# Pairwise products of embedding row sums feeding a three-layer MLP

A Trainium2 kernel in raw Bass, and a series of changes to it. Each change is traced through the code, then its result is given.

The kernel sums each embedding row over its 64 values, looks up the sums for 39 fields and 512 samples, multiplies them pairwise, and feeds the 741 products with 16 dense inputs through three layers. For the 29 small tables the row sums in `row_sums` are split into three bfloat16 parts and looked up by matmuls with one-hot matrices that the scalar engine builds; rows of the 10 large tables are gathered by indirect DMA and then summed. The tensor engine transposes the parts through `turn_ps` (the last time through bank 0 of `pair_ps`), selects the left and right factors of each pair into the two banks of `pair_ps`, and accumulates layer 1 in `h1_ps` over eight `STEPS`. The vector engine sums, splits, masks and multiplies, while the scalar engine copies transposed parts and left factors out of PSUM. Every engine has its own instruction stream, and counting semaphores such as `dve_steps`, `z_ready` and `left_copied` order their instructions.

## The inputs

The reference program's inputs, by name, type and shape:

~~~text
dense_ctx: float32 [512, 16]
ids: int32 [512, 39]
tbl_0: float32 [1250, 64]
tbl_1: float32 [12500, 64]
tbl_2: float32 [1250, 64]
tbl_3: float32 [1250, 64]
tbl_4: float32 [1000, 64]
tbl_5: float32 [1000, 64]
tbl_6: float32 [125000, 64]
tbl_7: float32 [12500, 64]
tbl_8: float32 [1250, 64]
tbl_9: float32 [125000, 64]
tbl_10: float32 [1250, 64]
tbl_11: float32 [1000, 64]
tbl_12: float32 [12500, 64]
tbl_13: float32 [1000, 64]
tbl_14: float32 [1000, 64]
tbl_15: float32 [12500, 64]
tbl_16: float32 [1000, 64]
tbl_17: float32 [125000, 64]
tbl_18: float32 [1250, 64]
tbl_19: float32 [1000, 64]
tbl_20: float32 [12500, 64]
tbl_21: float32 [1250, 64]
tbl_22: float32 [1000, 64]
tbl_23: float32 [1250, 64]
tbl_24: float32 [1000, 64]
tbl_25: float32 [1250, 64]
tbl_26: float32 [1000, 64]
tbl_27: float32 [1250, 64]
tbl_28: float32 [1000, 64]
tbl_29: float32 [12500, 64]
tbl_30: float32 [1250, 64]
tbl_31: float32 [1000, 64]
tbl_32: float32 [1250, 64]
tbl_33: float32 [12500, 64]
tbl_34: float32 [1250, 64]
tbl_35: float32 [1250, 64]
tbl_36: float32 [1000, 64]
tbl_37: float32 [1000, 64]
tbl_38: float32 [1000, 64]
W_top1: float32 [757, 512]
b_top1: float32 [512]
W_top2: float32 [512, 256]
b_top2: float32 [256]
W_top3: float32 [256, 1]
~~~

## The kernel

This version passes the check below.

~~~python
from contextlib import ExitStack
import numpy as np
import concourse.bass as bass
from concourse import mybir
P = 128
BATCH, NUM_FIELDS, DIM, DENSE = 512, 39, 64, 16
HIDDEN1, HIDDEN2 = 512, 256
TILES = BATCH // P
SPLIT = 3
SET = 32
BLOCKS = {0: 10, 1: 98, 2: 10, 3: 10, 4: 8, 5: 8, 6: 977, 7: 98, 8: 10, 9: 977, 10: 10, 11: 8, 12: 98,
          13: 8, 14: 8, 15: 98, 16: 8, 17: 977, 18: 10, 19: 8, 20: 98, 21: 10, 22: 8, 23: 10, 24: 8,
          25: 10, 26: 8, 27: 10, 28: 8, 29: 98, 30: 10, 31: 8, 32: 10, 33: 98, 34: 10, 35: 10, 36: 8,
          37: 8, 38: 8}
WIDE, NARROW = 10, 8
SMALL = [f for f in range(NUM_FIELDS) if BLOCKS[f] == NARROW] + [f for f in range(NUM_FIELDS) if BLOCKS[f] == WIDE]
LARGE = [f for f in range(NUM_FIELDS) if BLOCKS[f] > WIDE]
NS, NL = len(SMALL), len(LARGE)
GROUPS = [(0, 5, NARROW), (5, 5, NARROW), (10, 5, NARROW), (15, 4, WIDE), (19, 4, WIDE), (23, 3, WIDE), (26, 3, WIDE)]
FIRST_BLOCK = [sum(n * b for _, n, b in GROUPS[:g]) for g in range(len(GROUPS) + 1)]
ALL_BLOCKS = FIRST_BLOCK[-1]
SET_START = [0, 10, 19, NS]
PLACE = {}
for _i, _f in enumerate(SMALL):
    _s = max(s for s in range(3) if SET_START[s] <= _i)
    PLACE[_f] = SET * _s + SPLIT * (_i - SET_START[_s])
for _i, _f in enumerate(LARGE):
    PLACE[_f] = SET * 3 + SPLIT * _i
CHUNK_PAIRS = [105, 128, 128, 128, 128, 124]
CHUNK_ROWS = [CHUNK_PAIRS[0] + DENSE + 1] + CHUNK_PAIRS[1:]
CHUNKS = len(CHUNK_PAIRS)
def chunks_of_pairs():
    small = {f: n for n, f in enumerate(SMALL)}
    late = [GROUPS[g][0] for g in (3, 4, 5, 6)]
    both_small, one_large = [[] for _ in range(5)], [[] for _ in range(5)]
    for i in range(NUM_FIELDS):
        for j in range(i + 1, NUM_FIELDS):
            stage = sum(max(small.get(i, -1), small.get(j, -1)) >= n for n in late)
            (both_small if i in small and j in small else one_large)[stage].append((i, j))
    middle = both_small[1] + both_small[2]
    queue = (both_small[0] + middle[:128] + one_large[0] + one_large[1] + one_large[2] + middle[128:]
             + both_small[3] + one_large[3] + both_small[4] + one_large[4])
    assert len(queue) == sum(CHUNK_PAIRS) == NUM_FIELDS * (NUM_FIELDS - 1) // 2
    return [queue[sum(CHUNK_PAIRS[:c]):sum(CHUNK_PAIRS[:c + 1])] for c in range(CHUNKS)]
QUADS = -(-NS // 2)
HALF_SUMMED, HALF_WIDTH = (1, 2), 8
STEPS = [((0,), 0, 4), ((2,), 0, 2), ((1,), 0, 4), ((3,), 0, 2), ((2, 3), 2, 3), ((4,), 0, 3), ((5,), 0, 3),
         ((2, 3, 4, 5), 3, 4)]
EARLY = 3
TURNS = [(0, 64, 0, 4), (96, 128, 0, 2), (0, 96, 0, 4), (96, 128, 2, 3), (64, 96, 0, 4), (64, 96, 0, 4),
         (96, 128, 3, 4)]
def build(nc, ids, tables, large, consts, selectors, quad_w, w1, w2, dense_t, out):
    fp32, bf16, i32 = mybir.dt.float32, mybir.dt.bfloat16, mybir.dt.int32
    ALU, ACT, AX = mybir.AluOpType, mybir.ActivationFunctionType, mybir.AxisListType
    with ExitStack() as ctx:
        def sb(name, shape, dt):
            return ctx.enter_context(nc.sbuf_tensor(name, shape, dt))
        def sem(name):
            return ctx.enter_context(nc.semaphore(name))
        n_ids = TILES * NS
        ids_sb = sb("ids_sb", [P, TILES * NL + 2 * n_ids], i32)
        gather_ids = ids_sb[:, 0:TILES * NL]
        block_ids = ids_sb[:, TILES * NL:TILES * NL + n_ids]
        flat_ids = ids_sb[:, TILES * NL + n_ids:]
        block_of = sb("block_of", [P, n_ids], i32)
        row_of = sb("row_of", [P, n_ids], i32)
        row_sq = sb("row_sq", [P, n_ids], i32)
        row_sq_digit = sb("row_sq_digit", [P, 2, n_ids], i32)
        digits = sb("digits", [P, 3, n_ids], bf16)
        query = sb("query", [3, NS * BATCH], bf16)
        quad_w_sb = sb("quad_w_sb", [3, P], bf16)
        consts_sb = sb("consts_sb", [P, 1 + WIDE + 4 + P], fp32)
        one_minus_sq = consts_sb[:, 0:1]
        block_iota = consts_sb[:, 1:1 + WIDE]
        b2_sb = consts_sb[:, 1 + WIDE:3 + WIDE]
        w3_sb = consts_sb[:, 3 + WIDE:5 + WIDE]
        ident_f = consts_sb[:, 5 + WIDE:]
        sel_sb = sb("sel_sb", [P, 2 * CHUNKS + 1, P], bf16)
        ident = sel_sb[:, 2 * CHUNKS, :]
        tables_sb = sb("tables_sb", [P, ALL_BLOCKS, DIM], fp32)
        gathered = sb("gathered", [P, TILES, NL, DIM], fp32)
        row_sums = sb("row_sums", [P, ALL_BLOCKS], fp32)
        row_rest = sb("row_rest", [P, ALL_BLOCKS], fp32)
        row_parts = sb("row_parts", [P, SPLIT * ALL_BLOCKS], bf16)
        large_sums = sb("large_sums", [P, TILES, NL], fp32)
        large_rest = sb("large_rest", [P, TILES, NL], fp32)
        onehot = sb("onehot", [P, NS, BATCH], bf16)
        mask = sb("mask", [P, TILES * ALL_BLOCKS], bf16)
        masked = sb("masked", [P, 2, 512], fp32)
        parts = sb("parts", [P, TILES, P], bf16)
        parts_t = sb("parts_t", [P, BATCH], bf16)
        zeros = sb("zeros", [P, 512], bf16)
        left = sb("left", [P, 2, 512], fp32)
        z = sb("z", [P, CHUNKS, BATCH], fp32)
        w1_sb = sb("w1_sb", [P, CHUNKS, HIDDEN1], fp32)
        w2_sb = sb("w2_sb", [P, HIDDEN1 // P, HIDDEN2], fp32)
        h1 = sb("h1", [P, HIDDEN1 // P, BATCH], fp32)
        h2 = sb("h2", [P, HIDDEN2 // P, BATCH], fp32)
        warm = sb("warm", [P, 1], fp32)
        y = sb("y", [1, BATCH], fp32)
        h1_ps = ctx.enter_context(nc.psum_tensor("h1_ps", [P, HIDDEN1 // P, 512], fp32))
        pair_ps = ctx.enter_context(nc.psum_tensor("pair_ps", [P, 2, 512], fp32))
        look_ps = ctx.enter_context(nc.psum_tensor("look_ps", [P, 512], fp32))
        turn_ps = ctx.enter_context(nc.psum_tensor("turn_ps", [P, 512], fp32))
        turn_bf = [ps.bitcast(bf16) for ps in [turn_ps[:, :]] * (len(TURNS) - 1) + [pair_ps[:, 0, :]]]
        def half_ps(g):
            return pair_ps[:, g % 2, 0:2 * GROUPS[g][2] * HALF_WIDTH].rearrange("p (c w) -> p c w", w=HALF_WIDTH)
        def quad_banks(u):
            return h1_ps[:, 2 * (u % 2):2 * (u % 2) + 2, :]
        h2_ps = [look_ps, turn_ps]
        y_ps = pair_ps[0:1, 1, :]
        ids_loaded = sem("ids_loaded")
        consts_loaded = sem("consts_loaded")
        quad_w_loaded = sem("quad_w_loaded")
        sel_loaded = sem("sel_loaded")
        tables_loaded = [[sem(f"tables_loaded_{g}_{half}") for half in range(2)] for g in range(len(GROUPS))]
        w1_loaded = [sem(f"w1_loaded_{n}") for n in range(4)]
        w2_loaded = sem("w2_loaded")
        dense_loaded = sem("dense_loaded")
        query_loaded = sem("query_loaded")
        rows_gathered = [sem(f"rows_gathered_{t}") for t in range(TILES)]
        out_stored = sem("out_stored")
        warmup_ready = sem("warmup_ready")
        zeros_set = sem("zeros_set")
        dve_steps = sem("dve_steps")
        digits_ready = sem("digits_ready")
        quads_ready = sem("quads_ready")
        half_summed = sem("half_summed")
        rows_summed = sem("rows_summed")
        onehots_ready = sem("onehots_ready")
        row_parts_ready = sem("row_parts_ready")
        lookups_ready = sem("lookups_ready")
        lookups_masked = sem("lookups_masked")
        small_parts_ready = sem("small_parts_ready")
        large_parts_ready = sem("large_parts_ready")
        turned = sem("turned")
        parts_t_ready = sem("parts_t_ready")
        pairs_selected = sem("pairs_selected")
        left_copied = sem("left_copied")
        z_ready = sem("z_ready")
        layer1_done = sem("layer1_done")
        h1_ready_act = sem("h1_ready_act")
        h1_ready_dve = sem("h1_ready_dve")
        layer2_done = sem("layer2_done")
        h2_ready_act = sem("h2_ready_act")
        h2_ready_dve = sem("h2_ready_dve")
        layer3_done = sem("layer3_done")
        y_ready = sem("y_ready")
        block = ctx.enter_context(nc.Block())
        @block.sync
        def _(sp):
            sp.dma_start(ids_sb[:, :], ids).then_inc(ids_loaded, 16)
            issued = []
            def load(dst, src, loaded):
                if len(issued) >= 2:
                    sp.wait_ge(issued[-2], 16)
                sp.dma_start(dst, src).then_inc(loaded, 16)
                issued.append(loaded)
            def load_tables(g):
                (_, count, blocks), a = GROUPS[g], FIRST_BLOCK[g]
                middle = a + count // 2 * blocks
                for n, part in enumerate((slice(a, middle), slice(middle, FIRST_BLOCK[g + 1]))):
                    load(tables_sb[:, part, :], tables[:, part, :], tables_loaded[g][n])
            def load_w1(n, first, end):
                load(w1_sb[:, first:end, :], w1[:, first:end, :], w1_loaded[n])
            load_tables(0)
            sp.wait_ge(digits_ready, 1)
            for k in range(3):
                sp.dma_start(query[k:k + 1, :].rearrange("k (p n) -> k p n", p=P), digits[:, k, :])\
                  .then_inc(query_loaded, 16)
            load_tables(1)
            load_tables(2)
            load_tables(3)
            load(sel_sb[:, :, :], selectors, sel_loaded)
            load(z[CHUNK_PAIRS[0]:CHUNK_ROWS[0], 0, :], dense_t, dense_loaded)
            load_w1(0, 0, 1)
            load_tables(4)
            load_w1(1, 1, 3)
            load_tables(5)
            load_tables(6)
            load_w1(2, 3, 4)
            load_w1(3, 4, 6)
            load(w2_sb[:, :, :], w2, w2_loaded)
            sp.wait_ge(y_ready, 2)
            sp.dma_start(out.rearrange("b a -> a b"), y[:, :]).then_inc(out_stored, 16)
            sp.wait_ge(out_stored, 16)
        @block.gpsimd
        def _(pool):
            pool.memset(zeros[:, :], 0.0).then_inc(warmup_ready, 1)
            pool.memset(parts[:, :, :], 0.0).then_inc(zeros_set, 1)
            pool.memset(parts_t[:, :], 0.0).then_inc(zeros_set, 1)
            pool.wait_ge(ids_loaded, 16)
            for t in range(TILES):
                for n in range(NL):
                    k = t * NL + n
                    pool.indirect_dma_start(
                        out=gathered[:, t, n, :], out_offset=None, in_=large[n],
                        in_offset=bass.IndirectOffsetOnAxis(ap=gather_ids[:, k:k + 1], axis=0))\
                        .then_inc(rows_gathered[t], 16)
        @block.scalar
        def _(act):
            act.dma_start(consts_sb[:, :], consts).then_inc(consts_loaded, 16)
            act.dma_start(quad_w_sb[:, :], quad_w).then_inc(quad_w_loaded, 16)
            act.wait_ge(consts_loaded, 16)
            nc.scalar.activation(warm[:, :], one_minus_sq, ACT.Relu)
            def make_onehots(first, end):
                for u in range(first, end):
                    fields = min(2, NS - 2 * u)
                    act.wait_ge(quads_ready, u + 1)
                    nc.scalar.activation(onehot[:, 2 * u:2 * u + fields, :], quad_banks(u)[:, 0:fields, :], ACT.Relu,
                                         bias=one_minus_sq).then_inc(onehots_ready, 1)
            def copy_turn(n):
                c0, c1, t0, t1 = TURNS[n]
                act.wait_ge(turned, n + 1)
                if n == 0:
                    act.wait_ge(zeros_set, 2)
                nc.scalar.activation(parts_t[c0:c1, t0 * P:t1 * P], turn_bf[n][c0:c1, t0 * P:t1 * P],
                                     ACT.Copy)\
                  .then_inc(parts_t_ready, 1)
            def copy_left(n):
                chunks, t0, t1 = STEPS[n]
                width = len(chunks) * (t1 - t0) * P
                act.wait_ge(pairs_selected, n + 1)
                if n >= 2:
                    act.wait_ge(z_ready, n - 1)
                nc.scalar.activation(left[:, n % 2, 0:width], pair_ps[:, 0, 0:width], ACT.Copy)\
                  .then_inc(left_copied, 1)
            def relu1(n, t0, t1):
                act.wait_ge(layer1_done, n + 1)
                nc.scalar.activation(h1[:, 0:2, t0 * P:t1 * P], h1_ps[:, 0:2, t0 * P:t1 * P], ACT.Relu)\
                  .then_inc(h1_ready_act, 1)
            def relu2(n, t0, t1):
                act.wait_ge(layer2_done, 2 * n + 1)
                nc.scalar.activation(h2[:, 0, t0 * P:t1 * P], h2_ps[0][:, t0 * P:t1 * P], ACT.Relu,
                                     bias=b2_sb[:, 0:1]).then_inc(h2_ready_act, 1)
            make_onehots(0, 12)
            copy_turn(0)
            make_onehots(12, 13)
            copy_left(0)
            make_onehots(13, QUADS)
            copy_turn(1)
            copy_left(1)
            copy_turn(2)
            copy_left(2)
            copy_left(3)
            copy_turn(3)
            copy_left(4)
            copy_turn(4)
            copy_left(5)
            copy_turn(5)
            copy_left(6)
            copy_turn(6)
            relu1(0, 0, EARLY)
            copy_left(7)
            relu2(0, 0, EARLY)
            relu1(1, EARLY, TILES)
            relu2(1, EARLY, TILES)
        @block.tensor
        def _(pe):
            def quads(first, end, warm=2):
                for u in range(first, end):
                    if u >= 2:
                        pe.wait_ge(onehots_ready, u - 1)
                    for f in range(2 * u, min(2 * u + 2, NS)):
                        last = nc.tensor.matmul(quad_banks(u)[:, f % 2, :], quad_w_sb[:, :],
                                                query[:, f * BATCH:(f + 1) * BATCH], start=True, stop=True)
                    last.then_inc(quads_ready, 1)
                    keep_warm(warm)
            def half_sum(g):
                b = FIRST_BLOCK[g + 1]
                a = b - 2 * GROUPS[g][2]
                pe.wait_ge(tables_loaded[g][0], 16)
                pe.wait_ge(tables_loaded[g][1], 16)
                for k in range(DIM // HALF_WIDTH):
                    last = nc.tensor.matmul(half_ps(g), ident_f,
                                            tables_sb[:, a:b, k * HALF_WIDTH:(k + 1) * HALF_WIDTH],
                                            start=(k == 0), stop=(k == DIM // HALF_WIDTH - 1))
                last.then_inc(half_summed, 1)
            def keep_warm(n, bank=turn_ps):
                for _ in range(n):
                    nc.tensor.matmul(bank[:, :], zeros[:, 0:P], zeros[:, :], start=True, stop=True)
            def lookups(g):
                first, count, blocks = GROUPS[g]
                n = SPLIT * blocks
                pe.wait_ge(row_parts_ready, g + 1)
                pe.wait_ge(onehots_ready, (first + count + 1) // 2)
                if g >= 1:
                    pe.wait_ge(lookups_masked, g)
                for t in range(TILES):
                    for f in range(count):
                        at = (t * count + f) * n
                        src = SPLIT * FIRST_BLOCK[g] + f * n
                        last = nc.tensor.matmul(look_ps[:, at:at + n], onehot[:, first + f, t * P:(t + 1) * P],
                                                row_parts[:, src:src + n], start=True, stop=True)
                last.then_inc(lookups_ready, 1)
            def turn(n):
                c0, c1, t0, t1 = TURNS[n]
                for t in range(t0, t1):
                    last = nc.tensor.transpose(turn_bf[n][c0:c1, t * P:(t + 1) * P], parts[:, t, c0:c1], ident)
                last.then_inc(turned, 1)
            def select(n):
                chunks, t0, t1 = STEPS[n]
                w = (t1 - t0) * P
                rows = {0: 64, 2: 96}.get(n, P)
                if n >= 1:
                    pe.wait_ge(z_ready, n)
                for side in range(2):
                    for i, c in enumerate(chunks):
                        last = nc.tensor.matmul(pair_ps[:, side, i * w:(i + 1) * w], sel_sb[0:rows, 2 * c + side, :],
                                                parts_t[0:rows, t0 * P:t1 * P], start=True, stop=True)
                last.then_inc(pairs_selected, 1)
            def layer1(n, between=lambda m: None):
                chunks, t0, t1 = STEPS[n]
                pe.wait_ge(z_ready, n + 1)
                for c in chunks:
                    rows = CHUNK_ROWS[c]
                    for m in range(HIDDEN1 // P):
                        last = nc.tensor.matmul(h1_ps[:, m, t0 * P:t1 * P], w1_sb[0:rows, c, m * P:(m + 1) * P],
                                                z[0:rows, c, t0 * P:t1 * P], start=(n == 0), stop=(c == CHUNKS - 1),
                                                skip_group_check=True)
                        between(m)
                if CHUNKS - 1 in chunks:
                    last.then_inc(layer1_done, 1)
            def layer2(n, t0, t1):
                pe.wait_ge(h1_ready_act, n + 1)
                for m in range(HIDDEN2 // P):
                    for k in range(HIDDEN1 // P):
                        if m == 0 and k == 2:
                            pe.wait_ge(h1_ready_dve, n + 1)
                        last = nc.tensor.matmul(h2_ps[m][:, t0 * P:t1 * P], w2_sb[:, k, m * P:(m + 1) * P],
                                                h1[:, k, t0 * P:t1 * P], start=(k == 0), stop=(k == HIDDEN1 // P - 1))
                    last.then_inc(layer2_done, 1)
            def layer3(n, t0, t1):
                for k in range(HIDDEN2 // P):
                    pe.wait_ge(h2_ready_act if k == 0 else h2_ready_dve, n + 1)
                    last = nc.tensor.matmul(y_ps[:, t0 * P:t1 * P], w3_sb[:, k:k + 1],
                                            h2[:, k, t0 * P:t1 * P], start=(k == 0), stop=(k == HIDDEN2 // P - 1))
                last.then_inc(layer3_done, 1)
            pe.wait_ge(warmup_ready, 1)
            keep_warm(20)
            pe.wait_ge(quad_w_loaded, 16)
            pe.wait_ge(query_loaded, 3 * 16)
            quads(0, 5)
            lookups(0)
            half_sum(1)
            quads(5, 8)
            lookups(1)
            half_sum(2)
            quads(8, 10)
            keep_warm(5)
            lookups(2)
            quads(10, 12)
            lookups(3)
            pe.wait_ge(sel_loaded, 16)
            pe.wait_ge(small_parts_ready, 3)
            turn(0)
            quads(12, 13, 0)
            pe.wait_ge(rows_summed, 2)
            pe.wait_ge(parts_t_ready, 1)
            select(0)
            quads(13, QUADS, 2)
            pe.wait_ge(large_parts_ready, 2)
            turn(1)
            pe.wait_ge(onehots_ready, QUADS)
            keep_warm(4, h1_ps[:, 3, :])
            pe.wait_ge(parts_t_ready, 2)
            select(1)
            pe.wait_ge(w1_loaded[0], 16)
            pe.wait_ge(dense_loaded, 16)
            layer1(0, lambda m: m == 2 and lookups(4))
            pe.wait_ge(small_parts_ready, 5)
            turn(2)
            pe.wait_ge(parts_t_ready, 3)
            select(2)
            pe.wait_ge(w1_loaded[1], 16)
            layer1(1)
            select(3)
            layer1(2)
            lookups(5)
            pe.wait_ge(large_parts_ready, 3)
            turn(3)
            pe.wait_ge(parts_t_ready, 4)
            select(4)
            pe.wait_ge(w1_loaded[2], 16)
            layer1(3)
            pe.wait_ge(small_parts_ready, 6)
            turn(4)
            pe.wait_ge(parts_t_ready, 5)
            select(5)
            layer1(4)
            lookups(6)
            pe.wait_ge(w1_loaded[3], 16)
            layer1(5)
            pe.wait_ge(small_parts_ready, 7)
            turn(5)
            pe.wait_ge(parts_t_ready, 6)
            select(6)
            keep_warm(3)
            layer1(6)
            pe.wait_ge(large_parts_ready, 4)
            turn(6)
            pe.wait_ge(parts_t_ready, 7)
            select(7)
            pe.wait_ge(w2_loaded, 16)
            layer2(0, 0, EARLY)
            layer1(7)
            layer3(0, 0, EARLY)
            layer2(1, EARLY, TILES)
            pe.wait_ge(y_ready, 1)
            layer3(1, EARLY, TILES)
        @block.vector
        def _(dve):
            chain = [0]
            def link(instruction):
                chain[0] += 1
                instruction.then_inc(dve_steps, 1)
                dve.wait_ge(dve_steps, chain[0])
            def split(total, rest, hi, mid, lo, done, between=(lambda: None, lambda: None)):
                nc.vector.tensor_copy(hi, total).then_inc(dve_steps, 1)
                chain[0] += 1
                after_hi = chain[0]
                between[0]()
                dve.wait_ge(dve_steps, after_hi)
                nc.vector.tensor_tensor(rest, total, hi, ALU.subtract).then_inc(dve_steps, 1)
                chain[0] += 1
                after_rest = chain[0]
                between[1]()
                dve.wait_ge(dve_steps, after_rest)
                link(nc.vector.tensor_copy(mid, rest))
                nc.vector.tensor_tensor(lo, rest, mid, ALU.subtract).then_inc(done, 1)
            def sum_rows(g, half):
                (_, count, blocks), a, b = GROUPS[g], FIRST_BLOCK[g], FIRST_BLOCK[g + 1]
                middle = a + count // 2 * blocks
                first, end = ((a, middle), (middle, b - 2 * blocks if g in HALF_SUMMED else b))[half]
                dve.wait_ge(tables_loaded[g][half], 16)
                nc.vector.tensor_reduce(row_sums[:, first:end], tables_sb[:, first:end, :], op=ALU.add, axis=AX.X)\
                  .then_inc(dve_steps, 1)
                chain[0] += 1
            def sum_halves(g):
                b = FIRST_BLOCK[g + 1]
                dve.wait_ge(half_summed, g)
                nc.vector.tensor_reduce(row_sums[:, b - 2 * GROUPS[g][2]:b], half_ps(g), op=ALU.add, axis=AX.X)\
                  .then_inc(rows_summed, 1)
                dve.wait_ge(rows_summed, g)
            def split_rows(g, between=(lambda: None, lambda: None)):
                _, count, blocks = GROUPS[g]
                a, b = FIRST_BLOCK[g], FIRST_BLOCK[g + 1]
                dve.wait_ge(dve_steps, chain[0])
                by_part = row_parts[:, SPLIT * a:SPLIT * b].rearrange("p (f s c) -> p f s c", s=SPLIT, c=blocks)
                split(row_sums[:, a:b].rearrange("p (f c) -> p f c", c=blocks),
                      row_rest[:, a:b].rearrange("p (f c) -> p f c", c=blocks),
                      by_part[:, :, 0, :], by_part[:, :, 1, :], by_part[:, :, 2, :], row_parts_ready, between)
            def keep_block(g):
                _, count, blocks = GROUPS[g]
                n = TILES * count
                keep = mask[:, TILES * FIRST_BLOCK[g]:TILES * FIRST_BLOCK[g + 1]].rearrange("p (n c) -> p n c", c=blocks)
                dve.wait_ge(lookups_ready, g + 1)
                nc.vector.tensor_tensor(
                    masked[:, g % 2, 0:n * SPLIT * blocks].rearrange("p (n s c) -> p n s c", s=SPLIT, c=blocks),
                    look_ps[:, 0:n * SPLIT * blocks].rearrange("p (n s c) -> p n s c", s=SPLIT, c=blocks),
                    keep.unsqueeze(2).to_broadcast([P, n, SPLIT, blocks]), ALU.mult).then_inc(lookups_masked, 1)
            def sum_blocks(g):
                first, count, blocks = GROUPS[g]
                place = PLACE[SMALL[first]]
                dve.wait_ge(lookups_masked, g + 1)
                if g in (3, 5, 6):
                    dve.wait_ge(turned, {3: 1, 5: 3, 6: 5}[g])
                with nc.allow_low_precision(reason="a sum of one bfloat16 value and zeros is exact"):
                    nc.vector.tensor_reduce(
                        parts[:, :, place:place + SPLIT * count],
                        masked[:, g % 2, 0:TILES * count * SPLIT * blocks]
                        .rearrange("p (t m c) -> p t m c", t=TILES, c=blocks),
                        op=ALU.add, axis=AX.X).then_inc(small_parts_ready, 1)
            def large_parts(t):
                dve.wait_ge(rows_gathered[t], NL * 16)
                link(nc.vector.tensor_reduce(large_sums[:, t, :], gathered[:, t, :, :], op=ALU.add, axis=AX.X))
                by_part = parts[:, t, 3 * SET:3 * SET + SPLIT * NL].rearrange("p (f s) -> p f s", s=SPLIT)
                split(large_sums[:, t, :], large_rest[:, t, :], by_part[:, :, 0], by_part[:, :, 1], by_part[:, :, 2],
                      large_parts_ready)
            def multiply_pairs(n):
                chunks, t0, t1 = STEPS[n]
                w = (t1 - t0) * P
                rows = min(CHUNK_PAIRS[c] for c in chunks) if len(chunks) == 1 else P
                cols = slice(0, len(chunks) * w)
                dve.wait_ge(left_copied, n + 1)
                nc.vector.tensor_tensor(
                    z[0:rows, chunks[0]:chunks[0] + len(chunks), t0 * P:t1 * P],
                    pair_ps[0:rows, 1, cols].rearrange("p (c w) -> p c w", w=w),
                    left[0:rows, n % 2, cols].rearrange("p (c w) -> p c w", w=w), ALU.mult).then_inc(z_ready, 1)
            def relu1(n, t0, t1):
                dve.wait_ge(layer1_done, n + 1)
                nc.vector.tensor_scalar(h1[:, 2:4, t0 * P:t1 * P], h1_ps[:, 2:4, t0 * P:t1 * P], 0.0, None, ALU.max)\
                  .then_inc(h1_ready_dve, 1)
            def relu2(n, t0, t1):
                dve.wait_ge(layer2_done, 2 * n + 2)
                nc.vector.tensor_scalar(h2[:, 1, t0 * P:t1 * P], h2_ps[1][:, t0 * P:t1 * P], b2_sb[:, 1:2], 0.0,
                                        ALU.add, ALU.max).then_inc(h2_ready_dve, 1)
            def copy_y(n, t0, t1):
                dve.wait_ge(layer3_done, n + 1)
                nc.vector.tensor_copy(y[:, t0 * P:t1 * P], y_ps[:, t0 * P:t1 * P]).then_inc(y_ready, 1)
            dve.wait_ge(ids_loaded, 16)
            link(nc.vector.tensor_scalar(row_of[:, :], flat_ids, P - 1, None, ALU.bitwise_and))
            nc.vector.tensor_copy(digits[:, 2, :], row_of[:, :])
            link(nc.vector.tensor_tensor(row_sq[:, :], row_of[:, :], row_of[:, :], ALU.mult))
            nc.vector.tensor_scalar(row_sq_digit[:, 0, :], row_sq[:, :], 7, None, ALU.logical_shift_right)
            link(nc.vector.tensor_scalar(row_sq_digit[:, 1, :], row_sq[:, :], P - 1, None, ALU.bitwise_and))
            nc.vector.tensor_copy(digits[:, 0:2, :], row_sq_digit[:, :, :]).then_inc(digits_ready, 1)
            link(nc.vector.tensor_scalar(block_of[:, :], block_ids, 7, None, ALU.logical_shift_right))
            dve.wait_ge(consts_loaded, 16)
            for g0, g1 in ((0, 3), (3, len(GROUPS))):
                a, b, blocks = GROUPS[g0][0], GROUPS[g1 - 1][0] + GROUPS[g1 - 1][1], GROUPS[g0][2]
                n = TILES * (b - a)
                at = TILES * FIRST_BLOCK[g0]
                link(nc.vector.tensor_tensor(
                    mask[:, at:at + n * blocks].rearrange("p (n c) -> p n c", c=blocks),
                    block_of[:, TILES * a:TILES * b].unsqueeze(2).to_broadcast([P, n, blocks]),
                    block_iota[:, 0:blocks].unsqueeze(1).to_broadcast([P, n, blocks]), ALU.is_equal))
            dve.wait_ge(zeros_set, 2)
            sum_rows(0, 0)
            sum_rows(0, 1)
            split_rows(0)
            sum_rows(1, 0)
            sum_rows(1, 1)
            keep_block(0)
            sum_blocks(0)
            sum_rows(2, 0)
            sum_halves(1)
            split_rows(1)
            sum_rows(2, 1)
            large_parts(0)
            keep_block(1)
            sum_blocks(1)
            sum_rows(3, 0)
            sum_halves(2)
            split_rows(2)
            sum_rows(3, 1)
            split_rows(3, (lambda: keep_block(2), lambda: sum_blocks(2)))
            large_parts(1)
            sum_rows(4, 0)
            multiply_pairs(0)
            sum_rows(4, 1)
            split_rows(4, (lambda: keep_block(3), lambda: sum_blocks(3)))
            multiply_pairs(1)
            sum_rows(5, 0)
            sum_rows(5, 1)
            split_rows(5, (lambda: keep_block(4), lambda: sum_blocks(4)))
            sum_rows(6, 0)
            multiply_pairs(2)
            sum_rows(6, 1)
            large_parts(2)
            split_rows(6, (lambda: keep_block(5), lambda: sum_blocks(5)))
            multiply_pairs(3)
            multiply_pairs(4)
            multiply_pairs(5)
            keep_block(6)
            sum_blocks(6)
            multiply_pairs(6)
            large_parts(3)
            relu1(0, 0, EARLY)
            multiply_pairs(7)
            relu2(0, 0, EARLY)
            relu1(1, EARLY, TILES)
            copy_y(0, 0, EARLY)
            relu2(1, EARLY, TILES)
            copy_y(1, EARLY, TILES)
def kernel(**inputs):
    import ml_dtypes
    import concourse.bacc as bacc
    from concourse.bass_utils import run_bass_kernel_spmd
    a = {k: np.asarray(v) for k, v in inputs.items()}
    for f in range(NUM_FIELDS):
        assert -(-a[f"tbl_{f}"].shape[0] // P) == BLOCKS[f]
    ids = a["ids"]
    by_tile = ids.reshape(TILES, P, NUM_FIELDS).transpose(1, 0, 2)
    ids_all = np.concatenate(
        [by_tile[:, :, LARGE].reshape(P, -1)]
        + [by_tile[:, :, SMALL[s:s + n]].reshape(P, -1) for s, n, _ in GROUPS]
        + [np.ascontiguousarray(ids[:, SMALL].T).reshape(P, -1)], axis=1)
    def blocked(f):
        rows = a[f"tbl_{f}"]
        padded = np.zeros((BLOCKS[f] * P, DIM), rows.dtype)
        padded[:rows.shape[0]] = rows
        return padded.reshape(BLOCKS[f], P, DIM).transpose(1, 0, 2)
    tables = np.concatenate([blocked(f) for f in SMALL], axis=1)
    chunks = chunks_of_pairs()
    number = {}
    for i in range(NUM_FIELDS):
        for j in range(i + 1, NUM_FIELDS):
            number[i, j] = len(number)
    w1 = np.zeros((P, CHUNKS, HIDDEN1), np.float32)
    selectors = np.zeros((P, 2 * CHUNKS + 1, P), ml_dtypes.bfloat16)
    for c, pairs in enumerate(chunks):
        w1[:len(pairs), c] = a["W_top1"][[number[p] for p in pairs]]
        for r, pair in enumerate(pairs):
            for side in range(2):
                selectors[PLACE[pair[side]]:PLACE[pair[side]] + SPLIT, 2 * c + side, r] = 1
    selectors[:, 2 * CHUNKS] = np.eye(P)
    w1[CHUNK_PAIRS[0]:CHUNK_ROWS[0] - 1, 0] = a["W_top1"][len(number):]
    w1[CHUNK_ROWS[0] - 1, 0] = a["b_top1"]
    dense_t = np.concatenate([a["dense_ctx"].T, np.ones((1, BATCH), np.float32)])
    w2 = a["W_top2"].reshape(HIDDEN1 // P, P, HIDDEN2).transpose(1, 0, 2)
    q = np.arange(P)
    consts = np.concatenate([(1 - q * q)[:, None], np.tile(np.arange(WIDE), (P, 1)),
                             a["b_top2"].reshape(-1, P).T, a["W_top3"].reshape(-1, P).T, np.eye(P)],
                            axis=1).astype(np.float32)
    quad_w = np.stack([np.full(P, -128), np.full(P, -1), 2 * q]).astype(ml_dtypes.bfloat16)
    arrays = {"ids": ids_all, "tables": tables}
    arrays.update({f"large_{f}": a[f"tbl_{f}"] for f in LARGE})
    arrays.update(consts=consts, selectors=selectors, quad_w=quad_w, w1=w1, w2=w2, dense_t=dense_t)
    arrays = {k: np.ascontiguousarray(v) for k, v in arrays.items()}
    nc = bacc.Bacc("TRN2", target_bir_lowering=False, num_devices=1)
    ap = {k: nc.dram_tensor(k, v.shape, mybir.dt.from_np(v.dtype), kind="ExternalInput").ap()
          for k, v in arrays.items()}
    out = nc.dram_tensor("out", (BATCH, 1), mybir.dt.float32, kind="ExternalOutput").ap()
    build(nc, ap["ids"], ap["tables"], [ap[f"large_{f}"] for f in LARGE], ap["consts"], ap["selectors"],
          ap["quad_w"], ap["w1"], ap["w2"], ap["dense_t"], out)
    result = run_bass_kernel_spmd(nc, [arrays], core_ids=[0])
    return result.results[0]["out"]
~~~

## The check

Each version is built for the chip and then run in the instruction-level simulator with its race detector on. The run must end, and the outputs must be finite and agree with the reference within bounds. A version can fail by a data race (a PSUM bank conflict among them), a semaphore race, a deadlock, NaN or inf, wrong values, a read of memory that it has not written, or a refusal by the build. The simulator fills memory that was never written with NaN and refuses most reads of bytes that still belong to an earlier tile.

## Change 1, to the kernel above

~~~diff
--- before.py
+++ after.py
@@ -44,6 +44,7 @@
     return [queue[sum(CHUNK_PAIRS[:c]):sum(CHUNK_PAIRS[:c + 1])] for c in range(CHUNKS)]
 QUADS = -(-NS // 2)
 HALF_SUMMED, HALF_WIDTH = (1, 2), 8
+ACT_SUMMED = {5: 2, 6: 1}
 STEPS = [((0,), 0, 4), ((2,), 0, 2), ((1,), 0, 4), ((3,), 0, 2), ((2, 3), 2, 3), ((4,), 0, 3), ((5,), 0, 3),
          ((2, 3, 4, 5), 3, 4)]
 EARLY = 3
@@ -431,7 +432,10 @@
             def sum_rows(g, half):
                 (_, count, blocks), a, b = GROUPS[g], FIRST_BLOCK[g], FIRST_BLOCK[g + 1]
                 middle = a + count // 2 * blocks
-                first, end = ((a, middle), (middle, b - 2 * blocks if g in HALF_SUMMED else b))[half]
+                others = 2 if g in HALF_SUMMED else ACT_SUMMED.get(g, 0)
+                first, end = ((a, middle), (middle, b - others * blocks))[half]
+                if first == end:
+                    return
                 dve.wait_ge(tables_loaded[g][half], 16)
                 nc.vector.tensor_reduce(row_sums[:, first:end], tables_sb[:, first:end, :], op=ALU.add, axis=AX.X)\
                   .then_inc(dve_steps, 1)
~~~

The change adds `ACT_SUMMED` and makes `sum_rows` stop short of the last two fields of group 5 and the last field of group 6, returning early when the range is empty. Two things are to be checked: whether every column of `row_sums` that `split_rows` reads is written beforehand, and whether `chain[0]` still equals the increments of `dve_steps` when `sum_rows` returns early.

`FIRST_BLOCK` is 0, 40, 80, 120, 160, 200, 230, 260, so group 5 owns columns 200 to 229 of `row_sums` and group 6 owns 230 to 259, ten per field. `sum_rows(5, 0)` reduces 200 to 209. In `sum_rows(5, 1)`, `middle` is 210 and `b - others * blocks` is 230 - 20 = 210, so the call returns. The two calls for group 6 cover 230 to 249. The other writer, `sum_halves`, is called for groups 1 and 2 only.

`split_rows(5)` still hands `row_sums[:, a:b]`, columns 200 to 229, to `split`, whose first instruction `nc.vector.tensor_copy(hi, total)` reads all thirty. Columns 210 to 229 have no writer. Columns 250 to 259 have the same fault, but `split_rows(6)` reads them later.

The `return` stands before `.then_inc(dve_steps, 1)` and before `chain[0] += 1`, so the skipped call adds to neither count and `dve.wait_ge(dve_steps, chain[0])` is met. Nothing stops the vector engine short of that copy, which reads twenty unwritten columns.

Verdict: it reads memory that it has not written, or goes out of bounds.

Result: the version read memory that it had not written, or went out of bounds.

~~~text
RuntimeError: Attempt to read data for sbuf tensor row_sums (id: 18) accessed memory that's partially uninitialized
~~~

## Change 2, to the kernel above

~~~diff
--- before.py
+++ after.py
@@ -44,6 +44,7 @@
     return [queue[sum(CHUNK_PAIRS[:c]):sum(CHUNK_PAIRS[:c + 1])] for c in range(CHUNKS)]
 QUADS = -(-NS // 2)
 HALF_SUMMED, HALF_WIDTH = (1, 2), 8
+ACT_SUMMED = {5: 2, 6: 1}
 STEPS = [((0,), 0, 4), ((2,), 0, 2), ((1,), 0, 4), ((3,), 0, 2), ((2, 3), 2, 3), ((4,), 0, 3), ((5,), 0, 3),
          ((2, 3, 4, 5), 3, 4)]
 EARLY = 3
@@ -96,6 +97,7 @@
         w2_sb = sb("w2_sb", [P, HIDDEN1 // P, HIDDEN2], fp32)
         h1 = sb("h1", [P, HIDDEN1 // P, BATCH], fp32)
         h2 = sb("h2", [P, HIDDEN2 // P, BATCH], fp32)
+        row_copy = sb("row_copy", [P, DIM], fp32)
         warm = sb("warm", [P, 1], fp32)
         y = sb("y", [1, BATCH], fp32)
         h1_ps = ctx.enter_context(nc.psum_tensor("h1_ps", [P, HIDDEN1 // P, 512], fp32))
@@ -127,6 +129,7 @@
         quads_ready = sem("quads_ready")
         half_summed = sem("half_summed")
         rows_summed = sem("rows_summed")
+        rows_summed_act = sem("rows_summed_act")
         onehots_ready = sem("onehots_ready")
         row_parts_ready = sem("row_parts_ready")
         lookups_ready = sem("lookups_ready")
@@ -209,6 +212,14 @@
                     act.wait_ge(quads_ready, u + 1)
                     nc.scalar.activation(onehot[:, 2 * u:2 * u + fields, :], quad_banks(u)[:, 0:fields, :], ACT.Relu,
                                          bias=one_minus_sq).then_inc(onehots_ready, 1)
+            def sum_field_rows(g):
+                act.wait_ge(tables_loaded[g][1], 16)
+                blocks, b = GROUPS[g][2], FIRST_BLOCK[g + 1]
+                for f in range(ACT_SUMMED[g]):
+                    for c in range(b - (f + 1) * blocks, b - f * blocks):
+                        last = nc.scalar.activation(row_copy[:, :], tables_sb[:, c, :], ACT.Copy,
+                                                    accum_out=row_sums[:, c:c + 1])
+                    last.then_inc(rows_summed_act, 1)
             def copy_turn(n):
                 c0, c1, t0, t1 = TURNS[n]
                 act.wait_ge(turned, n + 1)
@@ -240,9 +251,11 @@
             make_onehots(13, QUADS)
             copy_turn(1)
             copy_left(1)
+            sum_field_rows(5)
             copy_turn(2)
             copy_left(2)
             copy_left(3)
+            sum_field_rows(6)
             copy_turn(3)
             copy_left(4)
             copy_turn(4)
@@ -368,15 +381,16 @@
             pe.wait_ge(w1_loaded[0], 16)
             pe.wait_ge(dense_loaded, 16)
             layer1(0, lambda m: m == 2 and lookups(4))
+            keep_warm(3)
             pe.wait_ge(small_parts_ready, 5)
             turn(2)
+            keep_warm(3, pair_ps[:, 0, :])
             pe.wait_ge(parts_t_ready, 3)
             select(2)
             pe.wait_ge(w1_loaded[1], 16)
             layer1(1)
             select(3)
-            layer1(2)
-            lookups(5)
+            layer1(2, lambda m: m == 1 and lookups(5))
             pe.wait_ge(large_parts_ready, 3)
             turn(3)
             pe.wait_ge(parts_t_ready, 4)
@@ -431,7 +445,10 @@
             def sum_rows(g, half):
                 (_, count, blocks), a, b = GROUPS[g], FIRST_BLOCK[g], FIRST_BLOCK[g + 1]
                 middle = a + count // 2 * blocks
-                first, end = ((a, middle), (middle, b - 2 * blocks if g in HALF_SUMMED else b))[half]
+                others = 2 if g in HALF_SUMMED else ACT_SUMMED.get(g, 0)
+                first, end = ((a, middle), (middle, b - others * blocks))[half]
+                if first == end:
+                    return
                 dve.wait_ge(tables_loaded[g][half], 16)
                 nc.vector.tensor_reduce(row_sums[:, first:end], tables_sb[:, first:end, :], op=ALU.add, axis=AX.X)\
                   .then_inc(dve_steps, 1)
@@ -446,6 +463,8 @@
                 _, count, blocks = GROUPS[g]
                 a, b = FIRST_BLOCK[g], FIRST_BLOCK[g + 1]
                 dve.wait_ge(dve_steps, chain[0])
+                if g in ACT_SUMMED:
+                    dve.wait_ge(rows_summed_act, sum(n for h, n in ACT_SUMMED.items() if h <= g))
                 by_part = row_parts[:, SPLIT * a:SPLIT * b].rearrange("p (f s c) -> p f s c", s=SPLIT, c=blocks)
                 split(row_sums[:, a:b].rearrange("p (f c) -> p f c", c=blocks),
                       row_rest[:, a:b].rearrange("p (f c) -> p f c", c=blocks),
@@ -547,9 +566,9 @@
             sum_rows(6, 0)
             multiply_pairs(2)
             sum_rows(6, 1)
+            multiply_pairs(3)
             large_parts(2)
             split_rows(6, (lambda: keep_block(5), lambda: sum_blocks(5)))
-            multiply_pairs(3)
             multiply_pairs(4)
             multiply_pairs(5)
             keep_block(6)
~~~

The change moves some row sums of groups 5 and 6 to the scalar engine, with `row_copy` as elementwise output, moves `lookups(5)` and `multiply_pairs(3)`, and adds warm-up matmuls. Two things are to be checked: whether successive writes of `row_copy` in `sum_field_rows` are ordered as the race detector requires, and whether `copy_left(1)` has finished reading `pair_ps[:, 0, :]` before `keep_warm(3, pair_ps[:, 0, :])` writes it.

`sum_field_rows(5)` waits once, on `tables_loaded[g][1]`, and then issues ten activations for each of two fields, starting with `c` 220 and 221. Every one writes the same `row_copy[:, :]`, 64 fp32 values per partition. Only the tenth of a field carries `.then_inc(rows_summed_act, 1)`, and the scalar engine never waits on that semaphore. The Trainium skill's ScalarE page says back-to-back ACTIVATEs overlap by about 93 ns, so queue order does not put the first one's completion before the second. The writes for blocks 220 and 221 are two unsynchronised writes of one buffer. `row_copy` occurs only as this output, so no sum depends on the order of these writes; the race detector's rule is what breaks.

For `pair_ps[:, 0, :]`, the tensor engine first passes `pe.wait_ge(small_parts_ready, 5)`. The fifth increment is `sum_blocks(4)`, inside `split_rows(5)`, after `multiply_pairs(1)` waited for `left_copied` 2, which `copy_left(1)` raises. That place is ordered, and the race on `row_copy` remains.

Verdict: it fails with a data race.

Result: the version failed with a data race.

~~~text
RaceCondition: Single-core race (core 0)
WRITE(row_copy) without proper synchronization with prior op WRITE(row_copy) which is Activation instruction #23, but this WRITE is only synchronized with Activation instructions through #21.
Prior Instruction I-272 : ACT Activation wait:S[tables_loaded_5_1]>=16 out=[dt.float32@row_copy_set:[[64, 128], [1, 64]], dt.float32@row_sums_set+220:[[260, 128], [1, 1]]] in=[dt.float32@tables_sb_set+14080:[[16640, 128], [1, 64]], 0, 1, 0] func=ActivationFunctionType.Copy 
Current Instruction I-273 : ACT Activation out=[dt.float32@row_copy_set:[[64, 128], [1, 64]], dt.float32@row_sums_set+221:[[260, 128], [1, 1]]] in=[dt.float32@tables_sb_set+14144:[[16640, 128], [1, 64]], 0, 1, 0] func=ActivationFunctionType.Copy 
~~~

## Change 3, to the kernel above

~~~diff
--- before.py
+++ after.py
@@ -44,6 +44,7 @@
     return [queue[sum(CHUNK_PAIRS[:c]):sum(CHUNK_PAIRS[:c + 1])] for c in range(CHUNKS)]
 QUADS = -(-NS // 2)
 HALF_SUMMED, HALF_WIDTH = (1, 2), 8
+ACT_SUMMED = {5: 2, 6: 1}
 STEPS = [((0,), 0, 4), ((2,), 0, 2), ((1,), 0, 4), ((3,), 0, 2), ((2, 3), 2, 3), ((4,), 0, 3), ((5,), 0, 3),
          ((2, 3, 4, 5), 3, 4)]
 EARLY = 3
@@ -127,6 +128,7 @@
         quads_ready = sem("quads_ready")
         half_summed = sem("half_summed")
         rows_summed = sem("rows_summed")
+        rows_summed_act = sem("rows_summed_act")
         onehots_ready = sem("onehots_ready")
         row_parts_ready = sem("row_parts_ready")
         lookups_ready = sem("lookups_ready")
@@ -209,6 +211,14 @@
                     act.wait_ge(quads_ready, u + 1)
                     nc.scalar.activation(onehot[:, 2 * u:2 * u + fields, :], quad_banks(u)[:, 0:fields, :], ACT.Relu,
                                          bias=one_minus_sq).then_inc(onehots_ready, 1)
+            def sum_field_rows(g):
+                act.wait_ge(tables_loaded[g][1], 16)
+                blocks, b = GROUPS[g][2], FIRST_BLOCK[g + 1]
+                for f in range(ACT_SUMMED[g]):
+                    for c in range(b - (f + 1) * blocks, b - f * blocks):
+                        last = nc.scalar.activation(tables_sb[:, c, :], tables_sb[:, c, :], ACT.Copy,
+                                                    accum_out=row_sums[:, c:c + 1])
+                    last.then_inc(rows_summed_act, 1)
             def copy_turn(n):
                 c0, c1, t0, t1 = TURNS[n]
                 act.wait_ge(turned, n + 1)
@@ -240,9 +250,11 @@
             make_onehots(13, QUADS)
             copy_turn(1)
             copy_left(1)
+            sum_field_rows(5)
             copy_turn(2)
             copy_left(2)
             copy_left(3)
+            sum_field_rows(6)
             copy_turn(3)
             copy_left(4)
             copy_turn(4)
@@ -368,15 +380,16 @@
             pe.wait_ge(w1_loaded[0], 16)
             pe.wait_ge(dense_loaded, 16)
             layer1(0, lambda m: m == 2 and lookups(4))
+            keep_warm(3)
             pe.wait_ge(small_parts_ready, 5)
             turn(2)
+            keep_warm(3, pair_ps[:, 0, :])
             pe.wait_ge(parts_t_ready, 3)
             select(2)
             pe.wait_ge(w1_loaded[1], 16)
             layer1(1)
             select(3)
-            layer1(2)
-            lookups(5)
+            layer1(2, lambda m: m == 1 and lookups(5))
             pe.wait_ge(large_parts_ready, 3)
             turn(3)
             pe.wait_ge(parts_t_ready, 4)
@@ -431,7 +444,10 @@
             def sum_rows(g, half):
                 (_, count, blocks), a, b = GROUPS[g], FIRST_BLOCK[g], FIRST_BLOCK[g + 1]
                 middle = a + count // 2 * blocks
-                first, end = ((a, middle), (middle, b - 2 * blocks if g in HALF_SUMMED else b))[half]
+                others = 2 if g in HALF_SUMMED else ACT_SUMMED.get(g, 0)
+                first, end = ((a, middle), (middle, b - others * blocks))[half]
+                if first == end:
+                    return
                 dve.wait_ge(tables_loaded[g][half], 16)
                 nc.vector.tensor_reduce(row_sums[:, first:end], tables_sb[:, first:end, :], op=ALU.add, axis=AX.X)\
                   .then_inc(dve_steps, 1)
@@ -446,6 +462,8 @@
                 _, count, blocks = GROUPS[g]
                 a, b = FIRST_BLOCK[g], FIRST_BLOCK[g + 1]
                 dve.wait_ge(dve_steps, chain[0])
+                if g in ACT_SUMMED:
+                    dve.wait_ge(rows_summed_act, sum(n for h, n in ACT_SUMMED.items() if h <= g))
                 by_part = row_parts[:, SPLIT * a:SPLIT * b].rearrange("p (f s c) -> p f s c", s=SPLIT, c=blocks)
                 split(row_sums[:, a:b].rearrange("p (f c) -> p f c", c=blocks),
                       row_rest[:, a:b].rearrange("p (f c) -> p f c", c=blocks),
@@ -547,9 +565,9 @@
             sum_rows(6, 0)
             multiply_pairs(2)
             sum_rows(6, 1)
+            multiply_pairs(3)
             large_parts(2)
             split_rows(6, (lambda: keep_block(5), lambda: sum_blocks(5)))
-            multiply_pairs(3)
             multiply_pairs(4)
             multiply_pairs(5)
             keep_block(6)
~~~

The change moves some row sums of groups 5 and 6 to the scalar engine, copying `tables_sb` blocks onto themselves, moves `lookups(5)` and `multiply_pairs(3)`, and adds warm-up matmuls. Two things are to be checked: whether no other engine touches the `tables_sb` blocks that `sum_field_rows` rewrites without a wait between, and whether the waits on `rows_summed_act` in `split_rows` can be met and cover every column of `row_sums` it reads.

`sum_field_rows(5)` rewrites `tables_sb` blocks 220 to 229, then 210 to 219; `sum_field_rows(6)` rewrites 250 to 259. The DMAs that fill them are the second halves, 210 to 229 and 240 to 259, and `act.wait_ge(tables_loaded[g][1], 16)` waits for their full count. In groups 5 and 6 `sum_rows` now reads 200 to 209 and 230 to 249, and `half_sum` reads 64 to 79 and 104 to 119. Each activation reads and writes one block of its own, so the ranges are disjoint.

`split_rows(5)` waits for 2 and `split_rows(6)` for 3; the scalar engine gives 2 and then 1. Each increment sits on the tenth activation of a field; the Trainium skill's PSUM page makes ScalarE's queue strict FIFO and an attached increment fire on completion. With `dve_steps` this covers 200 to 229 and 230 to 259.

Before the first two increments the scalar engine needs `copy_left(1)`, which rests on `multiply_pairs(0)`. Before the third it needs `copy_left(3)`, which rests on `multiply_pairs(2)`. Both multiplies precede the respective `split_rows`. The moved `multiply_pairs(3)` needs `copy_left(3)` and so `select(3)`, which stands before `lookups(5)`; the moved `lookups(5)` needs `split_rows(5)` and `keep_block(4)`, which stand before `multiply_pairs(3)`. So no circle closes. The added `keep_warm` calls write banks whose last readers, `copy_turn(1)` and `copy_left(1)`, have finished by `parts_t_ready` 2 and `small_parts_ready` 5.

Verdict: it passes the check.

Result: the version passed the check.
